# A change to a kernel

A Trainium2 kernel in Tile. Each change is traced through the code before it is run; then its result is given, and at the end why.

## The inputs

The reference program's inputs, by name, type and shape:

~~~text
x: float32 [6250, 64]
src: int32 [206250]
dst: int32 [206250]
edge_attr_16: float32 [206250, 16]
edge_attr_32: float32 [206250, 32]
L0_gnn_W1: float32 [80, 64]
L0_gnn_b1: float32 [64]
L0_gnn_Wres: float32 [64, 64]
L0_gnn_bres: float32 [64]
L1_gnn_Wq0: float32 [64, 64]
L1_gnn_bq0: float32 [64]
L1_gnn_Wk0: float32 [64, 64]
L1_gnn_bk0: float32 [64]
L1_gnn_Wv0: float32 [64, 64]
L1_gnn_bv0: float32 [64]
L1_gnn_We0: float32 [32, 64]
L1_gnn_Ws0: float32 [64, 64]
L1_gnn_bs0: float32 [64]
L1_gnn_Wq1: float32 [64, 64]
L1_gnn_bq1: float32 [64]
L1_gnn_Wk1: float32 [64, 64]
L1_gnn_bk1: float32 [64]
L1_gnn_Wv1: float32 [64, 64]
L1_gnn_bv1: float32 [64]
L1_gnn_We1: float32 [32, 64]
L1_gnn_Ws1: float32 [64, 64]
L1_gnn_bs1: float32 [64]
L1_gnn_Wq2: float32 [64, 64]
L1_gnn_bq2: float32 [64]
L1_gnn_Wk2: float32 [64, 64]
L1_gnn_bk2: float32 [64]
L1_gnn_Wv2: float32 [64, 64]
L1_gnn_bv2: float32 [64]
L1_gnn_We2: float32 [32, 64]
L1_gnn_Ws2: float32 [64, 64]
L1_gnn_bs2: float32 [64]
L1_gnn_prelu_a: float32 []
~~~

## The kernel

This version passes the check below. Parts that the changes do not touch are left out, as marked.

~~~python
from contextlib import ExitStack
import concourse.bass as bass
import concourse.tile as tile
from concourse import mybir
from concourse.masks import make_identity
from concourse._compat import with_exitstack
F32 = mybir.dt.float32
BF16 = mybir.dt.bfloat16
I32 = mybir.dt.int32
F16 = mybir.dt.float16
AF = mybir.ActivationFunctionType
OP = mybir.AluOpType
AX = mybir.AxisListType
PSUM = bass.MemoryType.PSUM
P = 128
N, E, D = 6250, 206250, 64
NB = 49
NP = NB * P
CH = 512
NCH = 404
EP = NCH * CH
T = EP // P
BIG = 1.0e30
LAYERS = 3
HEADS = (2, 2, 1)
WE = 2048
NW = EP // WE
RUN = 256
NRUN = EP // RUN
WR = WE // RUN
SG = 7
NG0 = NB // SG
CAP = (66, 46, 44, 42, 41, 41, 40, 39, 39, 38, 38, 37, 37, 37, 36, 36, 36, 35, 35, 35, 34, 34, 34, 33, 33, 33, 33,
       32, 32, 32, 31, 31, 31, 31, 30, 30, 30, 29, 29, 28, 28, 28, 27, 27, 26, 26, 25, 24, 22)
LEAST = (44, 43, 42, 41, 40, 39, 39, 38, 38, 37, 37, 37, 36, 36, 36, 35, 35, 35, 34, 34, 34, 33, 33, 33, 32, 32, 32,
         32, 31, 31, 31, 30, 30, 30, 29, 29, 29, 28, 28, 28, 27, 27, 26, 26, 25, 24, 23, 21, 0)
assert len(CAP) == len(LEAST) == NB
MAXC = max(CAP)
CAP0 = {64: 48, 32: 49}
LOW, HIGH = 20, (CAP0[64], CAP0[32])
CLS = HIGH[0] - LOW + 1 + len(HIGH)
LOOK = RUN + SG * (MAXC + 1) + 3
RMAX = (EP - LOOK) // RUN
assert CAP[1] < HIGH[0] and LEAST[-2] > LOW and RMAX * RUN + LOOK - 1 >= E
OFF = [sum(CAP[:b]) for b in range(NB + 1)]
WOFF = [sum(CAP[:b]) - sum(LEAST[:b]) for b in range(NB + 1)]
up = lambda n, k: -(-n // k) * k
G32 = [up(c, 4) // 4 for c in CAP]
GOFF = [sum(G32[:b]) for b in range(NB + 1)]
CT = 8
FIN0 = [8, 8, 8, 8, 8, 4, 3, 2]
assert sum(FIN0) == NB
G = 4
NG = NCH // G
def lanes(b, j):
    return min([p for p in CAP0 if b == 0 and j >= CAP0[p]], default=P)
def runs(values):
    out, i = [], 0
    for j in range(1, len(values) + 1):
        if j == len(values) or values[j] != values[i]:
            out.append((values[i], i, j))
            i = j
    return out
@with_exitstack
def gnn_kernel(ctx: ExitStack, tc: tile.TileContext, x, src_t, dst_t, dst_row, ea16, ea32, eaT16, eaT32, w, out):
    nc = tc.nc
    cp = ctx.enter_context(tc.tile_pool(name="const", bufs=1))
    dr = ctx.enter_context(tc.tile_pool(name="dram", bufs=1, space=bass.MemoryType.DRAM))
    tabx = dr.tile([NP, 3 * D], F32, name="tabx")
    srcs = dr.tile([EP], I32, name="srcs")
    nbad_i = cp.tile([1, 1], I32, name="nbad_i")
    w0 = cp.tile([D + 1, 2 * D], F32, name="w0")
    wl = [cp.tile([D + 1, 4 * D], F32, name=f"wl{l}") for l in range(LAYERS)]
    slope = cp.tile([P, 1], F32, name="slope")
    ident = cp.tile([P, P], F32, name="ident")
    ones = cp.tile([P, P], F32, name="ones")
    bad = cp.tile([P, 5], F32, name="bad")
    k = ctx.enter_context(Kept(tc))
    with tc.tile_pool(name="chk", bufs=1) as p, tc.tile_pool(name="chk2", bufs=2) as p2, \
            tc.tile_pool(name="n0w", bufs=2) as wp, tc.tile_pool(name="chkp", bufs=1, space=PSUM) as pp, \
            tc.tile_pool(name="n0p", bufs=2, space=PSUM) as psum:
# ... lines 82 to 92 left out
        sf = p.tile([P, T], I32, name="sf")
# ... lines 94 to 111 left out
        def iota(n, mult, pattern=None):
            i = p.tile([P, n], I32, name="iota_i", bufs=2)
            nc.gpsimd.iota(i, pattern=pattern or [[1, n]], base=0, channel_multiplier=mult)
            f = p.tile([P, n], F32, name=f"iota{n}_{mult}")
            nc.gpsimd.tensor_copy(f, i)
            return f
        node = iota(NB + 1, NB)
        nc.gpsimd.memset(ones, 1.0)
        col = iota(P, 0)
        place = iota(NB, 1, [[P, NB]])
        before = p.tile([P, P], F32, name="before")
        nc.gpsimd.memset(before, 1.0)
        nc.gpsimd.affine_select(out=before, in_=before, compare_op=OP.is_gt, fill=0.0, base=0,
                                pattern=[[1, P]], channel_multiplier=-1)
        cap = p.tile([P, NB], F32, name="cap")
        least = p.tile([P, NB], F32, name="least")
        for t, values in ((k.cap, CAP), (least, LEAST)):
            for v, i, j in runs(values):
                nc.gpsimd.memset(t[:, i:j], float(v))
        nc.gpsimd.tensor_copy(cap, k.cap)
        nc.gpsimd.memset(cap[64:, 0:1], float(CAP0[64]))
        nc.gpsimd.memset(cap[32:64, 0:1], float(CAP0[32]))
        going = p.tile([P, CLS, NB], BF16, name="going")
        nc.gpsimd.memset(going, 1.0)
        nc.gpsimd.memset(going[:, :, 0:1], 0.0)
        near = p.tile([P, NB + 1], F32, name="near")
        nc.vector.tensor_scalar(near, node, -0.5, None, op0=OP.add)
        first = p.tile([NW, WR], F32, name="first")
        nc.vector.tensor_copy(first, prev.rearrange("w (c e) -> w c e", e=RUN)[:, :, 0])
        pb = pp.tile([P, WR, P], F32, name="pb")
# ... lines 142 to 144 left out
        run = p.tile([P, NG0], F32, name="run")
        run_i = p.tile([P, NG0], I32, name="run_i")
        less = p.tile([P, NB + 1], F32, name="less")
        def count(edges, b, to, shape, dt):
            lt = p2.tile(shape, dt, name=f"lt{len(shape)}")
            nc.vector.tensor_scalar(lt, edges, node[:, b:b + 1], None, op0=OP.is_lt, op1=OP.add, accum_out=to)
        def signs(edges, b, to, shape, dt):
            lt = p2.tile(shape, dt, name=f"sg{len(shape)}")
            nc.scalar.activation(lt, edges, AF.Sign, bias=near[:, b:b + 1], scale=-1.0, accum_out=to)
        NA = 3
# ... lines 155 to 158 left out
        nc.vector.tensor_scalar(run, run, float(RMAX), None, op0=OP.min)
# ... lines 160 to 169 left out
        fall = p.tile([NW, WE], BF16, name="fall")
        nc.vector.tensor_tensor(fall, prev, cur, op=OP.is_gt)
        for t0 in range(0, T, 4 * P):
            n4 = min(4, -(-(T - t0) // P))
            ps = psum.tile([P, 4, P], F32, name="ps", tag="pr_t")
            si = wp.tile([P, 4, P], I32, name="si")
            sff = wp.tile([P, 4 * P], F32, name="sff")
# ... lines 177 to 186 left out
        for g in range(NG0):
            f = p2.tile([P, LOOK], F32, name="look_f", bufs=3)
# ... lines 189 to 198 left out
        start = p.tile([P, NB + 1], F32, name="start")
# ... lines 200 to 202 left out
        nc.vector.tensor_scalar(start, start, 0.0, float(E), op0=OP.max, op1=OP.min)
        deg = p.tile([P, NB], F32, name="deg")
        nc.vector.tensor_sub(deg, start[:, 1:], start[:, :NB])
        nc.vector.tensor_scalar(deg, deg, 0.0, float(P - 1), op0=OP.max, op1=OP.min)
        whole = p.tile([P, 2, NB], I32, name="whole")
        nc.vector.tensor_copy(whole[:, 0], start[:, :NB])
        nc.vector.scalar_tensor_tensor(whole[:, 1], node[:, :NB], float(P), deg, op0=OP.mult, op1=OP.add)
        part = p.tile([P, 2, 2, NB], I32, name="part")
        nc.vector.tensor_single_scalar(part[:, :, 0], whole, 10, op=OP.logical_shift_right)
        nc.vector.tensor_single_scalar(part[:, :, 1], whole, 1023, op=OP.bitwise_and)
        of = p.tile([P, NB, 4], F16, name="of")
        nc.vector.tensor_copy(of, part.rearrange("p v i b -> p b (v i)"))
        cls = p.tile([P, NB], F32, name="cls")
        nc.vector.tensor_scalar(cls, deg, float(LOW), float(HIGH[0]), op0=OP.max, op1=OP.min)
        for h in HIGH:
            nc.vector.scalar_tensor_tensor(cls, deg, float(h), cls, op0=OP.is_gt, op1=OP.add)
        nc.vector.tensor_scalar(cls, cls, -float(LOW), float(CLS - 1), op0=OP.add, op1=OP.min)
        oh = p.tile([P, CLS, NB], BF16, name="oh")
        nc.vector.tensor_tensor(oh, col[:, :CLS, None].to_broadcast([P, CLS, NB]),
                                cls[:, None, :].to_broadcast([P, CLS, NB]), op=OP.is_equal)
        cnt = p.tile([P, CLS], F32, name="cnt")
        nc.vector.tensor_reduce(cnt, oh, axis=AX.X, op=OP.add)
        pc = pp.tile([P, 2, CLS], F32, name="pc", tag="pc")
        nc.tensor.matmul(pc[:, 0, :], ones, cnt, start=True, stop=True)
        nc.tensor.matmul(pc[:, 1, :], before, cnt, start=True, stop=True)
        cum = p.tile([P, CLS, NB], F32, name="cum")
        flat = lambda t: t.rearrange("p c b -> p (c b)")
        nc.vector.tensor_tensor_scan(flat(cum), flat(going), flat(oh), 0.0, op0=OP.mult, op1=OP.add)
        upto = p.tile([P, CLS], F32, name="upto")
# ... lines 232 to 236 left out
        at = p.tile([P, NB], F32, name="at")
        nc.vector.tensor_reduce(at, cum.rearrange("p c b -> p b c"), axis=AX.X, op=OP.add)
        int_i = p.tile([P, NB], I32, name="int_i")
        nc.vector.tensor_copy(int_i, at)
        half_i = p.tile([P, 2, NB], I32, name="half_i")
        nc.vector.tensor_single_scalar(half_i[:, 0], int_i, 7, op=OP.logical_shift_right)
        nc.vector.tensor_single_scalar(half_i[:, 1], int_i, P - 1, op=OP.bitwise_and)
        half = p.tile([P, 2, NB], F32, name="half")
        nc.vector.tensor_copy(half, half_i)
        pperm = pp.tile([P, 4, NB], F32, name="pperm", tag="pc")
        for b0 in range(0, NB, 7):
            to = p2.tile([P, 7, P], F16, name="to")
            nc.vector.tensor_tensor(to, col[:, None, :].to_broadcast([P, 7, P]),
                                    half[:, 1, b0:b0 + 7, None].to_broadcast([P, 7, P]), op=OP.is_equal)
            blk = p2.tile([P, 7, NB], F16, name="blk")
            nc.vector.tensor_tensor(blk, col[:, None, :NB].to_broadcast([P, 7, NB]),
                                    half[:, 0, b0:b0 + 7, None].to_broadcast([P, 7, NB]), op=OP.is_equal)
            val = p2.tile([P, 7, 4, NB], F16, name="val")
# ... lines 255 to 259 left out
        join = p.tile([P, 4, NB], F32, name="join")
        nc.vector.tensor_copy(join, pperm)
        nc.vector.scalar_tensor_tensor(k.at_i, join[:, 0], 1024.0, join[:, 1], op0=OP.mult, op1=OP.add)
        both_i = p.tile([P, NB], I32, name="both_i")
# ... lines 264 to 268 left out
        wn = p.tile([D + 1, 2 * D], F32, name="wn")
        nc.gpsimd.tensor_scalar(wn[:, :D], w0[:, :D], -1.0, 0.0, op0=OP.mult, op1=OP.add)
        nc.gpsimd.tensor_add(wn[:, D:], w0[:, :D], w0[:, D:])
        LG = 7
        to_tab = tabx.rearrange("(p b) f -> p b f", b=NB)
        for g0 in range(0, NB, LG):
            g1 = g0 + LG
            n = LG
            rx = wp.tile([P, LG, 3 * D], F32, name="rx")
            xg = xs[:, g0:g1]
            m = wp.tile([P, LG], F32, name="ln_m")
            nc.vector.tensor_reduce(m[:, :n], xg, axis=AX.X, op=OP.add)
            nc.vector.tensor_scalar(m[:, :n], m[:, :n], 1.0 / D, None, op0=OP.mult)
            hn = wp.tile([P, LG, D], F32, name="hn0")
            nc.gpsimd.tensor_sub(hn[:, :n], xg, m[:, :n, None].to_broadcast([P, n, D]))
            sq = wp.tile([P, LG, D], F32, name="ln_sq")
            nc.scalar.activation(sq[:, :n], hn[:, :n], AF.Square)
            v = wp.tile([P, LG], F32, name="ln_v")
# ... lines 287 to 291 left out
            for b0 in range(0, n, 4):
                nb = min(4, n - b0)
                pt = psum.tile([D, 4 * P], F32, name="pr_t")
                for b in range(nb):
                    nc.tensor.transpose(pt[:, b * P:(b + 1) * P], hn[:, b0 + b, :], ident)
                hT = wp.tile([D + 1, 4 * P], F32, name="hT")
                nc.gpsimd.memset(hT[D:D + 1, :], 1.0)
                nc.scalar.activation(hT[:D, :nb * P], pt[:, :nb * P], AF.Relu)
                po = psum.tile([P, 4, 2 * D], F32, name="pr_o")
# ... lines 301 to 306 left out
        nc.gpsimd.memset(k.rows[:, :, 4 * D + 1:], 0.0)
        nc.vector.tensor_reduce(bad[:NW, 0:1], fall, axis=AX.X, op=OP.max)
        no = p.tile([P, 2, NB], F32, name="no")
        nc.vector.tensor_tensor(no[:, 0], k.deg, cap, op=OP.is_gt)
        nc.vector.tensor_tensor(no[:, 1], k.deg, least, op=OP.is_lt)
        nc.vector.tensor_reduce(bad[:, 1:3], no, axis=AX.X, op=OP.add)
        for b in range(NB):
            if CAP[b] > LEAST[b]:
                s = slice(WOFF[b], WOFF[b + 1])
                nc.vector.tensor_scalar(k.full[:, s], col[:, LEAST[b]:CAP[b]], k.deg[:, b:b + 1], None, op0=OP.is_lt)
# ... lines 317 to 323 left out
    with tc.tile_pool(name="nb", bufs=1) as p, tc.tile_pool(name="nbp", bufs=1, space=PSUM) as pp:
        no = p.tile([P, 2, NB], F32, name="no_loop")
# ... lines 326 to 329 left out
        pbad = pp.tile([P, 5], F32, name="pbad")
        nc.tensor.matmul(pbad, ones, bad, start=True, stop=True)
        nbad = p.tile([1, 1], F32, name="nbad")
# ... lines 333 to 339 left out
class Kept:
    def __init__(self, tc):
        self.tc = tc
    def __enter__(self):
        self.stack = ExitStack()
        tc = self.tc
        cp = self.stack.enter_context(tc.tile_pool(name="kept", bufs=1))
        dr = self.stack.enter_context(tc.tile_pool(name="kdram", bufs=1, space=bass.MemoryType.DRAM))
        t = lambda name, shape, dt=F32: cp.tile([P] + shape, dt, name=name)
        self.num, self.deg, self.cap, self.ends = (t(n, [NB]) for n in ("num", "deg", "cap", "ends"))
# ... lines 350 to 352 left out
        self.x1 = t("x1", [NB, D])
        self.rows = t("rows", [NB, 4 * D + 4])
        self.src = [t(f"src{i}", [OFF[NB]], I32) for i in range(2)]
        self.w0blk = t("w0blk", [4 * D])
        self.wblk = [t(f"wblk{l}", [4 * D]) for l in range(LAYERS)]
        self.ws = [cp.tile([D + 1, 4 * D], F32, name=f"ws{l}") for l in range(LAYERS)]
        self.ht = [cp.tile([D + 1, 4 * P], F32, name=f"ht{i}") for i in range(2)]
        self.kv = [2 * D + 4, 2 * D, 2 * D]
        self.tab = [dr.tile([NP, self.kv[l]], F32, name=f"tab{l}") for l in range(LAYERS)]
        self.ean = dr.tile([P, GOFF[NB] * P], F32, name="ean")
        self.eat = dr.tile([P, GOFF[NB] * P], F32, name="eat")
        self.scattered = {}
        return self
    def close(self):
        self.stack.close()
    def __exit__(self, *a):
        self.stack.close()
def pick(nc, out, table, idx):
    return nc.gpsimd.indirect_dma_start(out=out, out_offset=None, in_=table,
                                        in_offset=bass.IndirectOffsetOnAxis(ap=idx, axis=0))
def scatter_rows(tc, k, table, idx, rows, most):
    i = tc.nc.gpsimd.indirect_dma_start(out=table, out_offset=bass.IndirectOffsetOnAxis(ap=idx, axis=0),
                                        in_=rows, in_offset=None, bounds_check=most, oob_is_err=False)
    group = k.scattered.setdefault(most, [])
    for j in group:
        tc.declare_no_dep(i.ins, j.ins, reason="distinct rows")
    group.append(i)
def layer0(tc, ea16, ea32, ident, tabx, srcs, k):
    nc = tc.nc
    with tc.tile_pool(name="g0", bufs=4) as gp, tc.tile_pool(name="e0", bufs=2) as ep, \
            tc.tile_pool(name="w0p", bufs=2) as wp, tc.tile_pool(name="t0p", bufs=2, space=PSUM) as tp, \
            tc.tile_pool(name="e0p", bufs=2, space=PSUM) as pp, tc.tile_pool(name="m0p", bufs=1, space=PSUM) as mp:
        eps = wp.tile([P, 1], F32, name="eps", bufs=1)
# ... lines 386 to 389 left out
        GN = max(FIN0)
        first = [sum(FIN0[:g]) for g in range(len(FIN0))]
        group = [g for g, n in enumerate(FIN0) for _ in range(n)]
        def load_e(b):
            n = up(CAP[b], 8)
            t = st["e16", b] = gp.tile([P, up(MAXC, 8) * 16], F32, name="e16")
            pick(nc, t[:, :n * 16], ea16, k.at_i[:, b:b + 1])
        def load_x(b):
            g = group[b]
            if b == first[g]:
                st["rx", g] = wp.tile([P, GN, 3 * D], F32, name="rx0", bufs=3)
                st["sum", g] = wp.tile([P, GN, D], F32, name="sum")
            pick(nc, st["rx", g][:, b - first[g], :], tabx[:, :], k.num_i[:, b:b + 1])
        def load_src(b):
            pick(nc, k.src[0][:, OFF[b]:OFF[b + 1]], srcs[:, None], k.at_i[:, b:b + 1])
            nc.scalar.copy(k.ends[:, b:b + 1], k.src[0][:, OFF[b + 1] - 1:OFF[b + 1]])
        def load_ea(b):
            at = k.at_i[:, b:b + 1]
            t = gp.tile([P, max(G32) * P], F32, name="e32", bufs=3)
            pick(nc, t[:, :G32[b] * P], ea32, at)
            nc.sync.dma_start(k.ean[:, GOFF[b] * P:GOFF[b + 1] * P], t[:, :G32[b] * P])
        def messages(b):
# ... lines 412 to 415 left out
            eT = ep.tile([P, up(MAXC, 8) // 8, P], F32, name="eT")
            for i0 in range(0, n, 4):
                i1 = min(n, i0 + 4)
                ps = tp.tile([P, 4, P], F32, name="turn")
# ... lines 420 to 422 left out
            msg = ep.tile([P, MAXC, D], F32, name="msg")
            for t0 in range(0, c, 16):
                n = min(16, c - t0)
                pm = pp.tile([P, 2, 2, 4, D], F32, name="pm")
# ... lines 427 to 453 left out
        def finish(g):
# ... lines 455 to 458 left out
            c = wp.tile([P, GN], F32, name="cnt")
            nc.vector.tensor_scalar(c[:, :n], k.deg[:, bs], 1.0, None, op0=OP.max)
            nc.vector.reciprocal(c[:, :n], c[:, :n])
            h = wp.tile([P, GN, D], F32, name="h0")
            nc.vector.tensor_mul(h[:, :n], s[:, :n], wide(c))
            nc.vector.tensor_add(h[:, :n], h[:, :n], rx[:, :n, D:2 * D])
            for b in range(b0, b0 + n):
                if LEAST[b] == 0:
                    alone = wp.tile([P, 1], F32, name="alone")
# ... lines 468 to 472 left out
            m = wp.tile([P, GN], F32, name="m0")
# ... lines 474 to 476 left out
            sq = wp.tile([P, GN, D], F32, name="sq", bufs=1)
            nc.vector.tensor_mul(sq[:, :n], h[:, :n], h[:, :n])
            v = wp.tile([P, GN], F32, name="v0")
# ... lines 480 to 483 left out
            for i0 in range(0, n, 4):
                i1 = min(n, i0 + 4)
                pt = mp.tile([D, 4 * P], F32, name="pt")
# ... lines 487 to 490 left out
                for i in range(i0, i1, 2):
                    m = min(2, i1 - i)
                    po = mp.tile([P, 2, 4 * D], F32, name="po")
# ... lines 494 to 496 left out
                    nc.scalar.copy(k.rows[:, b0 + i:b0 + i + m, :4 * D], po[:, :m])
        def put(b):
            scatter_rows(tc, k, k.tab[0][:, :], k.num_i[:, b:b + 1], k.rows[:, b, 2 * D:], NP - 1)
        ends = {first[g] + FIN0[g] - 1: g for g in range(len(FIN0))}
        wait = []
        with tc.manual_schedule(engines={mybir.EngineType.Pool}):
# ... lines 503 to 505 left out
            for b in range(NB):
                old = [r for r, at in wait if at <= b - 2][:2]
                wait = wait[len(old):]
                if b + 3 < NB:
                    load_e(b + 3)
# ... lines 511 to 523 left out
        for r, _ in wait:
            put(r)
def attention(tc, l, out, ident, slope, k):
    nc = tc.nc
    H = HEADS[l]
    C = D // H
    final = l == LAYERS - 1
    KV = k.kv[l]
    with tc.tile_pool(name=f"g{l + 1}", bufs=2) as gp, tc.tile_pool(name=f"e{l + 1}", bufs=3) as ep, \
            tc.tile_pool(name=f"w{l + 1}", bufs=2) as wp, tc.tile_pool(name=f"p{l + 1}", bufs=3, space=PSUM) as pp, \
            tc.tile_pool(name=f"s{l + 1}", bufs=2, space=PSUM) as sp, \
            tc.tile_pool(name=f"m{l + 1}", bufs=1, space=PSUM) as mp:
        idx = k.src[min(l, 1)]
        chunks = [[(t, min(CT, CAP[b] - t)) for t in range(0, CAP[b], CT)] for b in range(NB)]
        kvs, eas, late = {}, {}, {}
        def fetch(b):
            for t0, n in chunks[b]:
                kv = kvs[b, t0] = ep.tile([P, CT, KV], F32, name="kv", bufs=15 if l == 0 else 18)
                if lanes(b, t0 + n - 1) < P:
                    nc.vector.memset(kv, 0.0)
                for j in range(n):
                    o = OFF[b] + t0 + j
                    if o + 1 < OFF[b + 1]:
                        r = lanes(b, t0 + j)
                        pick(nc, kv[:r, j, :], k.tab[l][:, :], idx[:r, o:o + 1])
        def load(b):
            g = slice(GOFF[b] * P, GOFF[b + 1] * P)
            t = eas[b] = gp.tile([P, max(G32), P], F32, name="ea")
            flat = t.rearrange("p g n -> p (g n)")[:, :G32[b] * P]
            nc.sync.dma_start(flat, (k.ean if l == 0 else k.eat)[:, g])
        def turn(b):
            t = eas[b]
            o = gp.tile([P, max(G32), P], F32, name="eaT")
            for i0 in range(0, G32[b], 4):
                i1 = min(G32[b], i0 + 4)
                ps = mp.tile([P, 4, P], F32, name="turn")
                for i in range(i0, i1):
                    nc.tensor.transpose(ps[:, i - i0, :], t[:, i, :], ident)
                nc.scalar.copy(o[:, i0:i1], ps[:, :i1 - i0])
            nc.sync.dma_start(k.eat[:, GOFF[b] * P:GOFF[b + 1] * P],
                              o.rearrange("p g n -> p (g n)")[:, :G32[b] * P])
            eas[b] = o
        def process(b):
# ... lines 567 to 571 left out
            more = sp.tile([P, D + 2 * MAXC], F32, name="more")
# ... lines 573 to 576 left out
            al = wp.tile([P, 2, MAXC], F32, name="al")
            for t0, n in chunks[b]:
                kv = kvs[b, t0]
                pe = pp.tile([P, CT, D], F32, name="pe")
                for g in range(-(-n // 4)):
                    nc.tensor.matmul(pe[:, 4 * g:4 * g + 4].rearrange("p j f -> p (j f)"), ea[:, t0 // 4 + g, :],
                                     k.wblk[l], start=True, stop=True)
                m = n - (t0 + n == c)
                if m:
                    if l == 0:
                        nc.vector.tensor_copy(k.src[1][:, OFF[b] + t0:OFF[b] + t0 + m], kv[:, :m, 2 * D])
                    nc.vector.tensor_add(pair(kv[:, :m, :2 * D]), pair(kv[:, :m, :2 * D]),
                                         pe[:, :m, None, :].to_broadcast([P, m, 2, D]))
                if m < n:
                    nc.vector.tensor_add(pair(kv[:, m:n, :2 * D]), pair(own[:, None, 2 * D:4 * D]),
                                         pe[:, m:n, None, :].to_broadcast([P, 1, 2, D]))
                prod = wp.tile([P, CT, D], F32, name="prod")
                nc.vector.tensor_mul(prod[:, :n], kv[:, :n, :D], q[:, None, :].to_broadcast([P, n, D]))
                nc.vector.tensor_reduce(al[:, :H, t0:t0 + n].rearrange("p h j -> p j h"),
                                        prod[:, :n].rearrange("p j (h c) -> p j h c", h=H), axis=AX.X, op=OP.add)
# ... lines 597 to 601 left out
            m = wp.tile([P, 2], F32, name="m")
# ... lines 603 to 607 left out
            s = wp.tile([P, 2], F32, name="s")
# ... lines 609 to 611 left out
            some = wp.tile([P, -(-MAXC // CT), D], F32, name="some")
# ... lines 613 to 620 left out
            o = wp.tile([P, D], F32, name="o")
            nc.vector.tensor_reduce(o, some[:, :len(chunks[b])].rearrange("p i f -> p f i"), axis=AX.X, op=OP.add)
            hn = wp.tile([P, D], F32, name="hn", bufs=4)
# ... lines 624 to 626 left out
            if not final:
                neg = wp.tile([P, D], F32, name="neg")
                nc.vector.tensor_scalar(neg, hn, 0.0, slope[:, 0:1], op0=OP.min, op1=OP.mult)
                nc.vector.scalar_tensor_tensor(hn, hn, 0.0, neg, op0=OP.max, op1=OP.add)
                pt = mp.tile([D, P], F32, name="pt")
# ... lines 632 to 634 left out
                po = mp.tile([P, 4 * D], F32, name="po")
# ... lines 636 to 638 left out
            else:
                nc.vector.tensor_add(hn, hn, k.x1[:, b])
                late[b] = hn
        def put(b):
            if b in late:
                scatter_rows(tc, k, out, k.num_i[:, b:b + 1], late.pop(b), N - 1)
        load(0)
        fetch(0)
        for b in range(NB):
            if b + 1 < NB:
                load(b + 1)
                fetch(b + 1)
            put(b - 2)
            process(b)
        put(NB - 2)
        put(NB - 1)
@with_exitstack
def general(ctx: ExitStack, tc, x, src_t, dst_t, dst_row, ea16, ea32, eaT16, eaT32, w, out, ident, w0, wl, slope, k):
    nc = tc.nc
    cp = ctx.enter_context(tc.tile_pool(name="gconst", bufs=1))
    dr = ctx.enter_context(tc.tile_pool(name="gdram", bufs=1, space=bass.MemoryType.DRAM))
    qs = dr.tile([EP, D], F32, name="qs")
    res0 = dr.tile([EP, D], F32, name="res0")
    res = dr.tile([EP, D + 2], F32, name="res")
    kvt = dr.tile([NP, 2 * D], F32, name="kvt")
    ns = dr.tile([EP, 1], F32, name="ns")
    es16 = dr.tile([16, EP], F32, name="es16")
    es32 = dr.tile([32, EP], F32, name="es32")
    order = dr.tile([EP, 2], I32, name="order")
    sel = cp.tile([P, D + 2], F32, name="sel")
# ... lines 669 to 671 left out
    hsum = {1: cp.tile([D, P], F32, name="hsum1"), 2: cp.tile([D, P], F32, name="hsum2")}
# ... lines 673 to 677 left out
    w0e = cp.tile([16, D], F32, name="w0e")
    nc.sync.dma_start(w0e, w["L0_gnn_W1"][D:, :])
    wle = []
    for l in range(LAYERS):
        te = cp.tile([32, 2 * D], F32, name=f"wle{l}")
# ... lines 683 to 689 left out
    deg = cp.tile([P, NB], F32, name="deg")
    starti = cp.tile([P, NB], I32, name="starti")
    flagi = cp.tile([P, NB], I32, name="flagi")
    endi = cp.tile([P, NB], I32, name="endi")
    with tc.tile_pool(name="hist", bufs=2) as hp, tc.tile_pool(name="hist1", bufs=1) as h1, \
            tc.tile_pool(name="histp", bufs=1, space=PSUM) as pp:
        io_i = h1.tile([P, P], I32, name="io_i")
        nc.gpsimd.iota(io_i, pattern=[[1, P]], base=0, channel_multiplier=0)
        io = h1.tile([P, P], BF16, name="io")
        nc.vector.tensor_copy(io, io_i)
        dsti = h1.tile([P, T], I32, name="dsti")
# ... lines 701 to 703 left out
        lo_i = h1.tile([P, T], I32, name="lo_i")
        hi_i = h1.tile([P, T], I32, name="hi_i")
        lo = h1.tile([P, T], BF16, name="lo")
        hi = h1.tile([P, T], BF16, name="hi")
# ... lines 708 to 711 left out
        cnt = pp.tile([P, NB], F32, name="cnt")
        TB = 16
        for t0 in range(0, T, TB):
            ol = hp.tile([P, TB, P], BF16, name="ol")
            oh = hp.tile([P, TB, NB], BF16, name="oh")
# ... lines 717 to 723 left out
        upto = h1.tile([P, P], F32, name="upto")
# ... lines 725 to 727 left out
        ones = h1.tile([P, P], F32, name="ones")
        nc.gpsimd.memset(ones, 1.0)
        pin = pp.tile([P, NB], F32, name="pin")
        nc.tensor.matmul(pin, upto, deg, start=True, stop=True)
        ptot = pp.tile([P, NB], F32, name="ptot")
        nc.tensor.matmul(ptot, ones, deg, start=True, stop=True)
        tot = h1.tile([P, NB], F32, name="tot")
        nc.vector.tensor_copy(tot, ptot)
        cum = h1.tile([P, NB], F32, name="cum")
        nc.vector.tensor_tensor_scan(cum, ones[:, :NB], tot, 0.0, op0=OP.mult, op1=OP.add)
        incl = h1.tile([P, NB], F32, name="incl")
        nc.vector.tensor_sub(incl, cum, tot)
        nc.vector.tensor_add(incl, incl, pin)
        none = h1.tile([P, NB], F32, name="none")
        nc.vector.tensor_scalar(none, deg, 0.0, float(1 << 22), op0=OP.is_equal, op1=OP.mult)
        first = h1.tile([P, NB], F32, name="first")
        nc.vector.tensor_sub(first, incl, deg)
        last = h1.tile([P, NB], F32, name="last")
        nc.vector.tensor_scalar(last, incl, -1.0, None, op0=OP.add)
        nc.vector.tensor_scalar(last, last, 0.0, None, op0=OP.max)
        for pos, dest, plain in ((first, starti, flagi), (last, endi, None)):
            at = h1.tile([P, NB], F32, name="at", bufs=2)
            nc.vector.tensor_add(at, pos, none)
            ai = h1.tile([P, NB], I32, name="ai", bufs=2)
# ... lines 752 to 754 left out
            a, b, c = (h1.tile([P, NB], I32, name=f"bits{k}", bufs=2) for k in range(3))
# ... lines 756 to 760 left out
        nsone = h1.tile([P, T], F32, name="nsone")
        nc.vector.memset(nsone, 1.0)
        nc.sync.dma_start(ns.rearrange("(p t) o -> p (t o)", p=P), nsone)
        zc = h1.tile([P, G * 4 * D], F32, name="zc")
# ... lines 765 to 768 left out
        falls = h1.tile([P, T], I32, name="falls")
        after = h1.tile([P, T], I32, name="after")
        nc.sync.dma_start(falls, dst_row[:EP].rearrange("(p t) -> p t", p=P))
        nc.sync.dma_start(after, dst_row[1:].rearrange("(p t) -> p t", p=P))
        fallen = h1.tile([P, T], F32, name="fallen")
        nc.vector.tensor_tensor(fallen, falls, after, op=OP.is_gt)
        nfall = h1.tile([P, 1], F32, name="nfall")
        nc.vector.tensor_reduce(nfall, fallen, axis=AX.X, op=OP.add)
        pfall = pp.tile([P, 1], F32, name="pfall")
        nc.tensor.matmul(pfall, ones, nfall, start=True, stop=True)
        unsorted = h1.tile([P, 1], I32, name="unsorted")
# ... lines 780 to 782 left out
    def layernorm_relu(pool, src, dest):
        m = pool.tile([P, NB], F32, name="ln_m")
        nc.vector.tensor_reduce(m, src, axis=AX.X, op=OP.add)
        nc.vector.tensor_scalar(m, m, 1.0 / D, None, op0=OP.mult)
        nc.vector.tensor_sub(dest, src, m[:, :, None].to_broadcast([P, NB, D]))
        sq = pool.tile([P, NB, D], F32, name="ln_sq")
        nc.vector.tensor_mul(sq, dest, dest)
        v = pool.tile([P, NB], F32, name="ln_v")
# ... lines 791 to 796 left out
    def project(pool, psum, h, wt, width, dest):
        for b0 in range(0, NB, 4):
            nb = min(4, NB - b0)
            pt = psum.tile([D, 4 * P], F32, name="pr_t")
            for b in range(nb):
                nc.tensor.transpose(pt[:, b * P:(b + 1) * P], h[:, b0 + b, :], ident)
            hT = pool.tile([D + 1, 4 * P], F32, name="hT", bufs=3)
            nc.vector.memset(hT[D:D + 1, :], 1.0)
            nc.vector.tensor_copy(hT[:D, :nb * P], pt[:, :nb * P])
            for b in range(nb):
                po = psum.tile([P, 4 * D], F32, name="pr_o")
# ... lines 808 to 810 left out
    with tc.tile_pool(name="n0", bufs=1) as pool:
        ar = pool.tile([P, NB, 2 * D], F32, name="ar")
        with tc.tile_pool(name="n0p", bufs=2, space=PSUM) as psum:
# ... lines 814 to 817 left out
        got = pool.tile([P, NB, D], F32, name="got0")
        nc.vector.memset(got, 0.0)
        gather(tc, res0, endi, lambda b: got[:, b, :])
        r = pool.tile([P, NB], F32, name="rdeg")
        nc.vector.tensor_scalar(r, deg, 1.0, None, op0=OP.max)
# ... lines 823 to 828 left out
    for l in range(LAYERS):
        with tc.tile_pool(name=f"n{l + 1}", bufs=1) as pool:
            pr = pool.tile([P, NB, 4 * D], F32, name="pr")
            with tc.tile_pool(name=f"n{l + 1}p", bufs=2, space=PSUM) as psum:
# ... lines 833 to 837 left out
        with tc.tile_pool(name=f"m{l + 1}", bufs=1) as pool:
            got = pool.tile([P, NB, D + 2], F32, name="got")
# ... lines 840 to 842 left out
            s = pool.tile([P, NB, 2], F32, name="s")
            nc.vector.tensor_scalar(s, got[:, :, D:], 1e-16, None, op0=OP.add)
            nc.vector.reciprocal(s, s)
            o = pool.tile([P, NB, D], F32, name="o")
# ... lines 847 to 850 left out
            if l < LAYERS - 1:
                neg = pool.tile([P, NB, D], F32, name="neg")
# ... lines 853 to 859 left out
def sort_edges(tc, dsti, lo_i, hi_i, first, srci, ea16, ea32, es16, es32, order, ident):
    nc = tc.nc
    U = 4
    with tc.tile_pool(name="s1", bufs=1) as sp1, tc.tile_pool(name="s2", bufs=2) as sp, \
            tc.tile_pool(name="s1p", bufs=1, space=PSUM) as pp:
        eid = sp1.tile([P, T], I32, name="eid")
        nc.gpsimd.iota(eid, pattern=[[P, T]], base=0, channel_multiplier=1)
        col_i = sp1.tile([P, P], I32, name="col_i")
        nc.gpsimd.iota(col_i, pattern=[[1, P]], base=0, channel_multiplier=0)
        col = sp1.tile([P, P], F32, name="col")
        nc.vector.tensor_copy(col, col_i)
        earlier = sp1.tile([P, P], F32, name="earlier")
# ... lines 872 to 874 left out
        free = sp1.tile([P, NB], F32, name="free")
        nc.vector.tensor_copy(free, first)
        with tc.For_i(0, T, U) as t0:
            dst, lo, hi = (sp.tile([P, U], F32, name=n) for n in ("s_dst", "s_lo", "s_hi"))
            for dest, of in ((dst, dsti), (lo, lo_i), (hi, hi_i)):
                nc.vector.tensor_copy(dest, of[:, bass.ds(t0, U)])
            row = sp.tile([P, U, 2], I32, name="s_row")
            nc.vector.tensor_copy(row[:, :, 0], srci[:, bass.ds(t0, U)])
            nc.vector.tensor_copy(row[:, :, 1], eid[:, bass.ds(t0, U)])
            place = sp.tile([P, U], F32, name="s_place")
            for u in range(U):
                is_lo = sp.tile([P, P], F32, name="is_lo")
                nc.vector.tensor_scalar(is_lo, col, lo[:, u:u + 1], None, op0=OP.is_equal)
                is_hi = sp.tile([P, NB], F32, name="is_hi")
                nc.vector.tensor_scalar(is_hi, col[:, :NB], hi[:, u:u + 1], None, op0=OP.is_equal)
                pt = pp.tile([P, P], F32, name="s_t")
                nc.tensor.transpose(pt, is_lo, ident)
                lo_is = sp.tile([P, P], F32, name="lo_is")
                nc.scalar.copy(lo_is, pt)
                pd = pp.tile([P, P], F32, name="s_d")
                nc.tensor.transpose(pd, dst[:, u:u + 1].to_broadcast([P, P]), ident)
                same = sp.tile([P, P], F32, name="same")
                nc.vector.scalar_tensor_tensor(same, pd, dst[:, u:u + 1], earlier, op0=OP.is_equal, op1=OP.mult)
                rank = sp.tile([P, 1], F32, name="s_rank")
                nc.vector.tensor_reduce(rank, same, axis=AX.X, op=OP.add)
                pb = pp.tile([P, NB], F32, name="s_b")
                nc.tensor.matmul(pb, lo_is, free, start=True, stop=True)
                at = sp.tile([P, NB], F32, name="s_at")
                nc.vector.tensor_mul(at, is_hi, pb)
                base = sp.tile([P, 1], F32, name="s_base")
                nc.vector.tensor_reduce(base, at, axis=AX.X, op=OP.add)
                nc.vector.tensor_add(place[:, u:u + 1], base, rank)
                pn = pp.tile([P, NB], F32, name="s_n")
                nc.tensor.matmul(pn, is_lo, is_hi, start=True, stop=True)
                nc.vector.tensor_add(free, free, pn)
            place_i = sp.tile([P, U], I32, name="place_i")
# ... lines 911 to 915 left out
        with tc.For_i(0, T, U) as t0:
            row = sp.tile([P, U, 2], I32, name="o_row")
            nc.sync.dma_start(row, order[bass.ds(t0 * P, U * P), :].rearrange("(t p) c -> p t c", p=P))
            nc.vector.tensor_copy(srci[:, bass.ds(t0, U)], row[:, :, 0])
            at = sp.tile([P, U], I32, name="o_at")
            nc.vector.tensor_copy(at, row[:, :, 1])
            for k, ea, es, tag in ((16, ea16, es16, "s_t"), (32, ea32, es32, "s_d")):
                pe = pp.tile([k, U * P], F32, name=f"o_p{k}", tag=tag)
                for u in range(U):
                    got = sp.tile([P, k], F32, name=f"o_g{k}", bufs=4)
# ... lines 926 to 930 left out
                o = sp.tile([k, U * P], F32, name=f"o_e{k}")
                nc.scalar.copy(o, pe)
                nc.scalar.dma_start(es[:, bass.ds(t0 * P, U * P)], o)
def scatter(tc, table, idx, rows):
    nc = tc.nc
    done = []
    for b in range(NB):
        i = nc.gpsimd.indirect_dma_start(
            out=table[:, :], out_offset=bass.IndirectOffsetOnAxis(ap=idx[:, b:b + 1], axis=0),
            in_=rows(b), in_offset=None, bounds_check=EP - 1, oob_is_err=False)
        for j in done:
            tc.declare_no_dep(i.ins, j.ins, reason="distinct rows")
        done.append(i)
def gather(tc, table, idx, rows):
    nc = tc.nc
    for b in range(NB):
        nc.gpsimd.indirect_dma_start(
            out=rows(b), out_offset=None, in_=table[:, :],
            in_offset=bass.IndirectOffsetOnAxis(ap=idx[:, b:b + 1], axis=0),
            bounds_check=EP - 1, oob_is_err=False)
def flags(nc, pool, ns, c, n):
    t = pool.tile([n, CH], F32, name="ns", bufs=5)
    nc.sync.dma_start(t, ns[c * CH:(c + 1) * CH, :].rearrange("e o -> o e").to_broadcast([n, CH]))
    return t
def rows4(table, c):
    return table[c * CH:(c + 1) * CH, :].rearrange("(p j) f -> p (j f)", p=P)
def edges0(tc, qs, ns, eaT, res0, we, ident):
    nc = tc.nc
    with tc.tile_pool(name="g0", bufs=2) as gp, tc.tile_pool(name="e0", bufs=3) as ep, \
            tc.tile_pool(name="e0p", bufs=2, space=PSUM) as pp:
        loaded, st = {}, {}
        def load(g):
            ea = gp.tile([16, G * CH], F32, name="ea0")
            nc.sync.dma_start(ea, eaT[:, g * G * CH:(g + 1) * G * CH])
            q = gp.tile([P, G, 4 * D], F32, name="q0")
            nc.sync.dma_start(q, qs[g * G * CH:(g + 1) * G * CH, :].rearrange("(c p j) f -> p c (j f)", p=P, j=4))
            loaded[g] = ea, q
        def front(c):
# ... lines 969 to 976 left out
            pe = pp.tile([D, CH], F32, name="pe0")
            nc.tensor.matmul(pe, we, ea[:, cs], start=True, stop=True)
            pq = pp.tile([D, CH], F32, name="pq0")
            for j in range(4):
                nc.tensor.transpose(pq[:, j * P:(j + 1) * P], q[:, k, j * D:(j + 1) * D], ident)
            a = ep.tile([D, CH], F32, name="a0")
            nc.vector.tensor_tensor_scan(a, nb, pq, 0.0 if c == 0 else st["a", c - 1][:, CH - 1:CH],
                                         op0=OP.mult, op1=OP.add)
            msg = ep.tile([D, CH], F32, name="msg")
# ... lines 986 to 989 left out
        def back(c):
            acc = ep.tile([D, CH], F32, name="acc0")
            nc.vector.tensor_tensor_scan(acc, st.pop(("nb", c)), st.pop(("msg", c)),
                                         0.0 if c == 0 else st["acc", c - 1][:, CH - 1:CH],
                                         op0=OP.mult, op1=OP.add)
            st["acc", c] = acc
            po = pp.tile([P, 4 * D], F32, name="po0")
            for j in range(4):
                nc.tensor.transpose(po[:, j * D:(j + 1) * D], acc[:, j * P:(j + 1) * P], ident[:D, :D])
            o = ep.tile([P, 4 * D], F32, name="o0")
            nc.scalar.copy(o, po)
            nc.scalar.dma_start(rows4(res0, c), o)
# ... lines 1002 to 1009 left out
def edges(tc, qs, ns, kvt, srci, eaT, res, we, hsum, sel, ident):
    nc = tc.nc
    with tc.tile_pool(name="g", bufs=2) as gp, tc.tile_pool(name="e", bufs=3) as ep, \
            tc.tile_pool(name="ep3", bufs=3, space=PSUM) as pp3, tc.tile_pool(name="ep2", bufs=2, space=PSUM) as pp2, \
            tc.tile_pool(name="ep1", bufs=1, space=PSUM) as pp1:
        loaded, kvg, st = {}, {}, {}
        def load(g):
            ea = gp.tile([32, G * CH], F32, name="ea")
            nc.sync.dma_start(ea, eaT[:, g * G * CH:(g + 1) * G * CH])
            q = gp.tile([P, G, 4 * D], F32, name="q")
            nc.sync.dma_start(q, qs[g * G * CH:(g + 1) * G * CH, :].rearrange("(c p j) f -> p c (j f)", p=P, j=4))
            loaded[g] = ea, q
        def fetch(c):
            t = ep.tile([P, 4, 2 * D], F32, name="kvg", bufs=6)
            for j in range(4):
                nc.gpsimd.indirect_dma_start(
                    out=t[:, j, :], out_offset=None, in_=kvt[:, :],
                    in_offset=bass.IndirectOffsetOnAxis(ap=srci[:, 4 * c + j:4 * c + j + 1], axis=0))
            kvg[c] = t
        def front(c):
# ... lines 1030 to 1040 left out
            pq = pp2.tile([D, CH], F32, name="pq")
            for j in range(4):
                nc.tensor.transpose(pq[:, j * P:(j + 1) * P], q[:, k, j * D:(j + 1) * D], ident)
            pkv = pp3.tile([P, CH], F32, name="pkv")
# ... lines 1045 to 1047 left out
            qx = ep.tile([D, CH], F32, name="qx")
            nc.vector.tensor_tensor_scan(qx, nb[:D, :], pq, 0.0 if c == 0 else st["qx", c - 1][:, CH - 1:CH],
                                         op0=OP.mult, op1=OP.add)
            prod = ep.tile([D, CH], F32, name="prod", bufs=2)
            nc.vector.tensor_mul(prod, qx, pkv[:D, :])
            bias = ep.tile([P, CH], F32, name="bias")
            nc.scalar.activation(bias, nb, AF.Copy, bias=-BIG, scale=BIG)
            st["qx", c], st["kv", c], st["prod", c], st["bias", c] = qx, pkv, prod, bias
        def mid(c):
            pa = pp2.tile([P, CH], F32, name="pa")
            nc.tensor.matmul(pa, hsum, st.pop(("prod", c)), start=True, stop=True)
            m = ep.tile([P, CH + 1], F32, name="m")
# ... lines 1060 to 1065 left out
            z = ep.tile([P, 2, CH], F32, name="z")
# ... lines 1067 to 1071 left out
        def back(c):
            z, pkv = st.pop(("z", c)), st.pop(("kv", c))
            nc.vector.tensor_mul(z[D:, 1, :], z[D:, 1, :], pkv[D:, :])
            acc = ep.tile([P, CH], F32, name="acc")
# ... lines 1076 to 1079 left out
            po = pp1.tile([P, 4 * (D + 2)], F32, name="po")
# ... lines 1081 to 1083 left out
            o = ep.tile([P, 4 * (D + 2)], F32, name="o")
# ... lines 1085 to 1098 left out
_W = ["L0_gnn_W1", "L0_gnn_b1", "L0_gnn_Wres", "L0_gnn_bres"] + [
    f"L1_gnn_{s}{l}" for l in range(LAYERS) for s in ("Wq", "bq", "Wk", "bk", "Wv", "bv", "We", "Ws", "bs")
] + ["L1_gnn_prelu_a"]
def kernel(**inputs):
# ... lines 1103 to 1107 left out
    def given(name, a):
        a = np.ascontiguousarray(a)
        arrays[f"in_{name}_dram"] = a
        return nc.dram_tensor(f"in_{name}_dram", a.shape, mybir.dt.from_np(a.dtype), kind="ExternalInput").ap()
    def padded(a, n, value=0):
        a = np.asarray(a)
        return np.concatenate([a, np.full((n - len(a),) + a.shape[1:], value, a.dtype)])
    def by_tile(a):
        return a.reshape(T, P).T
# ... lines 1117 to 1120 left out
    ea = [padded(inputs["edge_attr_16"], EP), padded(inputs["edge_attr_32"], EP)]
# ... lines 1122 to 1124 left out
    out = nc.dram_tensor("out_0_dram", (N, D), F32, kind="ExternalOutput").ap()
# ... lines 1126 to 1130 left out
~~~

## The check

Each version is built for the chip and then run in the instruction-level simulator with its race detector on. The run must end, and the outputs must be finite and agree with the reference within bounds. A version can fail by a data race, a semaphore race, a deadlock, NaN or inf, wrong values, a read of memory that it has not written, or a refusal by the build. The simulator fills memory that was never written with NaN and refuses most reads of bytes that still belong to an earlier tile. Tile gives a tile its slot at its first write; tiles of one tag take their slots in the order in which the code first writes them, while other ready work may be reordered; a deadlock over slots is found when the kernel is built. The race detector takes semaphore waits and drains, with what follows from them, as order. Queue order serves between TensorE's matmuls and transposes, except in the row-tile case below; on another engine it does not order a compute instruction's write after an earlier compute instruction's read, whatever the distance. It also counts as data races, when nothing orders them, two engines on one PSUM bank and 32-partition quadrant, reads included; two matmuls from different row tiles of one tiling mode into one bank and quadrant; and two Pool instructions in which different Q7 cores both read or both write the same 16 partitions, the cores being counted from each operand's start partition. A wait on an engine's compute instruction covers its earlier compute instructions. Most reads of SBUF or PSUM bytes last written under another tensor's name are refused, padding included.

## Change 1, to the kernel above

~~~diff
--- before.py
+++ after.py
@@ -36,9 +36,11 @@
          32, 31, 31, 31, 30, 30, 30, 29, 29, 29, 28, 28, 28, 27, 27, 26, 26, 25, 24, 23, 21, 0)
 assert len(CAP) == len(LEAST) == NB
 MAXC = max(CAP)
-CAP0 = {64: 48, 32: 49}
-LOW, HIGH = 20, (CAP0[64], CAP0[32])
-CLS = HIGH[0] - LOW + 1 + len(HIGH)
+OWN0 = 49
+SHARE = OWN0 + CAP[-1] - 2
+NOVER = CAP[0] - 1 - OWN0
+LOW, HIGH = 20, (OWN0, OWN0 + 1)
+CLS = HIGH[0] - LOW + 2 + len(HIGH)
 LOOK = RUN + SG * (MAXC + 1) + 3
 RMAX = (EP - LOOK) // RUN
 assert CAP[1] < HIGH[0] and LEAST[-2] > LOW and RMAX * RUN + LOOK - 1 >= E
@@ -52,8 +54,6 @@
 assert sum(FIN0) == NB
 G = 4
 NG = NCH // G
-def lanes(b, j):
-    return min([p for p in CAP0 if b == 0 and j >= CAP0[p]], default=P)
 def runs(values):
     out, i = [], 0
     for j in range(1, len(values) + 1):
@@ -123,14 +123,10 @@
         nc.gpsimd.memset(before, 1.0)
         nc.gpsimd.affine_select(out=before, in_=before, compare_op=OP.is_gt, fill=0.0, base=0,
                                 pattern=[[1, P]], channel_multiplier=-1)
-        cap = p.tile([P, NB], F32, name="cap")
         least = p.tile([P, NB], F32, name="least")
         for t, values in ((k.cap, CAP), (least, LEAST)):
             for v, i, j in runs(values):
                 nc.gpsimd.memset(t[:, i:j], float(v))
-        nc.gpsimd.tensor_copy(cap, k.cap)
-        nc.gpsimd.memset(cap[64:, 0:1], float(CAP0[64]))
-        nc.gpsimd.memset(cap[32:64, 0:1], float(CAP0[32]))
         going = p.tile([P, CLS, NB], BF16, name="going")
         nc.gpsimd.memset(going, 1.0)
         nc.gpsimd.memset(going[:, :, 0:1], 0.0)
@@ -216,6 +212,7 @@
         nc.vector.tensor_scalar(cls, deg, float(LOW), float(HIGH[0]), op0=OP.max, op1=OP.min)
         for h in HIGH:
             nc.vector.scalar_tensor_tensor(cls, deg, float(h), cls, op0=OP.is_gt, op1=OP.add)
+        nc.vector.scalar_tensor_tensor(cls, deg, 0.0, cls, op0=OP.is_gt, op1=OP.add)
         nc.vector.tensor_scalar(cls, cls, -float(LOW), float(CLS - 1), op0=OP.add, op1=OP.min)
         oh = p.tile([P, CLS, NB], BF16, name="oh")
         nc.vector.tensor_tensor(oh, col[:, :CLS, None].to_broadcast([P, CLS, NB]),
@@ -243,6 +240,10 @@
         nc.vector.tensor_single_scalar(half_i[:, 1], int_i, P - 1, op=OP.bitwise_and)
         half = p.tile([P, 2, NB], F32, name="half")
         nc.vector.tensor_copy(half, half_i)
+        turned = p.tile([P, NB], F32, name="turned")
+        nc.vector.tensor_scalar(turned, half[:, 1], -2.0, float(P - 1), op0=OP.mult, op1=OP.add)
+        nc.vector.scalar_tensor_tensor(turned, half[:, 0], float(NB - 1), turned, op0=OP.is_equal, op1=OP.mult)
+        nc.vector.tensor_add(half[:, 1], half[:, 1], turned)
         pperm = pp.tile([P, 4, NB], F32, name="pperm", tag="pc")
         for b0 in range(0, NB, 7):
             to = p2.tile([P, 7, P], F16, name="to")
@@ -307,9 +308,16 @@
         nc.gpsimd.memset(k.rows[:, :, 4 * D + 1:], 0.0)
         nc.vector.tensor_reduce(bad[:NW, 0:1], fall, axis=AX.X, op=OP.max)
         no = p.tile([P, 2, NB], F32, name="no")
-        nc.vector.tensor_tensor(no[:, 0], k.deg, cap, op=OP.is_gt)
+        nc.vector.tensor_tensor(no[:, 0], k.deg, k.cap, op=OP.is_gt)
         nc.vector.tensor_tensor(no[:, 1], k.deg, least, op=OP.is_lt)
         nc.vector.tensor_reduce(bad[:, 1:3], no, axis=AX.X, op=OP.add)
+        over = p.tile([P, 2], F32, name="over")
+        nc.vector.tensor_scalar(over[:, 0:1], k.deg[:, 0:1], float(CAP[0] - 1), -float(OWN0), op0=OP.min, op1=OP.add)
+        nc.vector.tensor_scalar(over[:, 1:2], k.deg[:, NB - 1:], float(CAP[-1] - 1), None, op0=OP.min)
+        nc.vector.tensor_add(over[:, 1:2], over[:, 1:2], over[:, 0:1])
+        nc.vector.tensor_scalar(over[:, 1:2], over[:, 1:2], float(CAP[-1] - 1), None, op0=OP.is_gt)
+        nc.vector.scalar_tensor_tensor(bad[:, 4:5], over[:, 0:1], 0.0, over[:, 1:2], op0=OP.is_gt, op1=OP.mult)
+        nc.vector.tensor_scalar(k.over, col[:, OWN0:CAP[0] - 1], k.deg[:, 0:1], None, op0=OP.is_lt)
         for b in range(NB):
             if CAP[b] > LEAST[b]:
                 s = slice(WOFF[b], WOFF[b + 1])
@@ -350,6 +358,8 @@
         self.num_i, self.at_i = t("num_i", [NB], I32), t("at_i", [NB], I32)
         self.full = t("full", [WOFF[NB]])
         self.lack = t("lack", [WOFF[NB]])
+        self.over = t("over", [NOVER])
+        self.shared = t("shared", [NOVER])
         self.x1 = t("x1", [NB, D])
         self.rows = t("rows", [NB, 4 * D + 4])
         self.src = [t(f"src{i}", [OFF[NB]], I32) for i in range(2)]
@@ -523,6 +533,14 @@
                     wait += [(r, b) for r in range(first[g], first[g] + FIN0[g])]
         for r, _ in wait:
             put(r)
+        share(nc, k)
+def share(nc, k):
+    a = k.src[0][:, OFF[0] + OWN0:OFF[0] + CAP[0] - 1]
+    b = k.src[0][:, OFF[NB - 1]:OFF[NB]][:, SHARE - OWN0:SHARE - (CAP[0] - 1):-1]
+    d = k.shared
+    nc.vector.tensor_sub(d, a, b)
+    nc.vector.tensor_mul(d, d, k.over)
+    nc.vector.tensor_add(b, b, d)
 def attention(tc, l, out, ident, slope, k):
     nc = tc.nc
     H = HEADS[l]
@@ -539,13 +557,19 @@
         def fetch(b):
             for t0, n in chunks[b]:
                 kv = kvs[b, t0] = ep.tile([P, CT, KV], F32, name="kv", bufs=15 if l == 0 else 18)
-                if lanes(b, t0 + n - 1) < P:
-                    nc.vector.memset(kv, 0.0)
-                for j in range(n):
+                for j in range(own_tiles(b, t0, n)):
                     o = OFF[b] + t0 + j
-                    if o + 1 < OFF[b + 1]:
-                        r = lanes(b, t0 + j)
-                        pick(nc, kv[:r, j, :], k.tab[l][:, :], idx[:r, o:o + 1])
+                    pick(nc, kv[:, j, :], k.tab[l][:, :], idx[:, o:o + 1])
+        def own_tiles(b, t0, n):
+            return max(0, min(n, (OWN0 if b == 0 else CAP[b] - 1) - t0))
+        def shared(t0, n):
+            out, t = [], max(t0, OWN0)
+            while t < min(t0 + n, CAP[0] - 1):
+                c, i = divmod(SHARE - t, CT)
+                u = min(t0 + n, CAP[0] - 1, t + i + 1)
+                out.append((t - t0, u - t0, kvs[NB - 1, c * CT][:, i - (u - t) + 1:i + 1, :2 * D][:, ::-1]))
+                t = u
+            return out
         def load(b):
             g = slice(GOFF[b] * P, GOFF[b + 1] * P)
             t = eas[b] = gp.tile([P, max(G32), P], F32, name="ea")
@@ -581,15 +605,18 @@
                 for g in range(-(-n // 4)):
                     nc.tensor.matmul(pe[:, 4 * g:4 * g + 4].rearrange("p j f -> p (j f)"), ea[:, t0 // 4 + g, :],
                                      k.wblk[l], start=True, stop=True)
-                m = n - (t0 + n == c)
+                m = own_tiles(b, t0, n)
                 if m:
                     if l == 0:
                         nc.vector.tensor_copy(k.src[1][:, OFF[b] + t0:OFF[b] + t0 + m], kv[:, :m, 2 * D])
                     nc.vector.tensor_add(pair(kv[:, :m, :2 * D]), pair(kv[:, :m, :2 * D]),
                                          pe[:, :m, None, :].to_broadcast([P, m, 2, D]))
-                if m < n:
-                    nc.vector.tensor_add(pair(kv[:, m:n, :2 * D]), pair(own[:, None, 2 * D:4 * D]),
-                                         pe[:, m:n, None, :].to_broadcast([P, 1, 2, D]))
+                for i, j, rows in shared(t0, n) if b == 0 else []:
+                    nc.vector.tensor_add(pair(kv[:, i:j, :2 * D]), pair(rows),
+                                         pe[:, i:j, None, :].to_broadcast([P, j - i, 2, D]))
+                if t0 + n == c:
+                    nc.vector.tensor_add(pair(kv[:, n - 1:n, :2 * D]), pair(own[:, None, 2 * D:4 * D]),
+                                         pe[:, n - 1:n, None, :].to_broadcast([P, 1, 2, D]))
                 prod = wp.tile([P, CT, D], F32, name="prod")
                 nc.vector.tensor_mul(prod[:, :n], kv[:, :n, :D], q[:, None, :].to_broadcast([P, n, D]))
                 nc.vector.tensor_reduce(al[:, :H, t0:t0 + n].rearrange("p h j -> p j h"),
@@ -642,16 +669,20 @@
         def put(b):
             if b in late:
                 scatter_rows(tc, k, out, k.num_i[:, b:b + 1], late.pop(b), N - 1)
-        load(0)
-        fetch(0)
-        for b in range(NB):
-            if b + 1 < NB:
-                load(b + 1)
-                fetch(b + 1)
-            put(b - 2)
+        order = [0, NB - 1] + list(range(1, NB - 1))
+        for b in order[:2]:
+            load(b)
+            fetch(b)
+        for i, b in enumerate(order):
+            if i and i + 1 < NB:
+                load(order[i + 1])
+            if i and i + 1 < NB:
+                fetch(order[i + 1])
+            if i > 1:
+                put(order[i - 2])
             process(b)
-        put(NB - 2)
-        put(NB - 1)
+        put(order[-2])
+        put(order[-1])
 @with_exitstack
 def general(ctx: ExitStack, tc, x, src_t, dst_t, dst_row, ea16, ea32, eaT16, eaT32, w, out, ident, w0, wl, slope, k):
     nc = tc.nc
~~~

### Trace

1. Hunks in diff order.
 - Constants: `OWN0=49`, `SHARE=49+22-2=69`, `NOVER=66-1-49=16`, `HIGH=(49,50)`, `CLS=49-20+2+2=33` (it was 31).
 - `lanes` removed; the `cap` tile and its three Pool writes removed.
 - `cls` gains a `deg > 0` term.
 - `turned` mirrors the lane number of nodes placed in block 48.
 - `no[:, 0]` compares with `k.cap`; `over` is written to `bad[:, 4:5]`; `k.over` is filled.
 - `Kept` gains `over` and `shared`, [P,16] each.
 - `share` rewrites part of `k.src[0]` after layer 0.
 - `fetch` gathers `own_tiles` columns on all lanes; `shared` lists slices of block 48's `kv`.
 - `process` takes three sources for `kv`.
 - The block order becomes 0, 48, 1, ..., 47.

2. Classes. Degree 0 gives 20+0-20=0; 1 to 20 give 1; 49 gives 49+1-20=30; 50 gives 31; 51 and more give 52-20=32. `CLS-1` is 32, so all 33 classes have a column. The asserts hold: 46 < 49 and 21 > 20. `oh`, `going`, `cum` and `cnt` all take their size from `CLS`. `pc` is [P,2,33], 264 bytes, within one bank. Lines 232 to 236 are left out, but this shape is symbolic in all that is printed.

3. Does the mirror stay a permutation? `turned = (127 - 2*h1) * (h0 == 48)`, then `half[:,1] += turned`: in block 48 h1 becomes 127-h1, elsewhere it is unchanged. Both are integers under 128, exact in fp32. `to` and `blk` read `half` after the add and in the same program order. The 6272-6250=22 pad nodes, degree 0 and class 0, sort last and now lie on lanes 0 to 21, opposite the largest nodes of block 0.

4. Is each remaining lane with an overflow able to borrow? The passing caps allowed a degree over 49 only on lanes below 32. Nodes of degree 51 or more come first, then those of degree 50. Lanes from 22 meet block 48 nodes, whose low classes hold degree at most 20; an overflow of 1 fits with 20 in the 21 own slots. Where it does not fit, `over[:, 1:2]` becomes 1 and `bad[:, 4:5]` flags it. Whether lines 326 to 329 also write column 4 cannot be seen; if so, only that flag would be affected, not a case where the borrowing fits.

5. The slot arithmetic of `share`. `a` is columns 49 to 64 of block 0; `b` is `20:4:-1`, columns 20 to 5 of block 48: 16 each, equal to `NOVER`. `d=(a-b)*over`, `b+=d` gives `a` where `t < deg`, else `b`. Sources are node numbers, far below 2^24, so the fp32 arithmetic that the Trainium skill states for VectorE is exact. Column 21, the one `k.ends` takes, is untouched. `k.over` is written from `col` and `k.deg` before its pool closes, and `k.shared` by the subtraction.

6. Do borrowed slots collide with block 48's own? A node with degree d uses slots 0 to d-1 (21 being `own`). Overflow v uses slots 20 down to 21-v. Collision needs d+v > 21, which is the flagged condition.

7. Slices from `shared`.
 - Chunk t0=48, n=8: t=49, divmod(20,8)=(2,4), u=54, slice 0:5 reversed, tiles 20..16. Then t=54, 15 gives (1,7), u=56, slice 6:8 reversed, tiles 15,14.
 - Chunk 56: t=56, 13 gives (1,5), u=62, slice 0:6; t=62, 7 gives (0,7), u=64, slice 6:8.
 - Chunk 64, n=2: t=64, 5 gives (0,5), u=65, slice 5:6; then `own` at n-1=1.
 Every column of the chunks is written in `:2*D` before `prod` reads `:D`.

8. Is block 48's `kv` written and still raw then? `fetch(48)` writes columns 0..7, 0..7 and 0..4 (own 5 of 6), tiles 0 to 20, on all 128 lanes. `process(0)` comes first in the order and `process(48)` adds `pe` in place afterwards; Tile tracks that write after read as a dependency, so the DVE queue need not be relied on.

9. Slots of tag `kv`, 15 buffers for l=0. First writes: block 0 chunks 0 to 48 in `fetch(0)`, 7 tiles; block 48, 3 tiles; then in `process(0)` chunks 56 and 64, 2 tiles. Total 12 before any reuse. At i=1 `fetch(1)` writes 6: three free slots, and three from block 0, finished by `process(0)`, which is earlier in code. At i=2 `fetch(2)` follows `process(48)`: live are 6 of block 1 plus 6. Could a late first write block in a middle trip? Blocks 4 and 5, CAP 41, have a sixth chunk of one column first written in `process`: 5+6+1=12 at most, within 15. No cycle; 18 buffers are easier still.

10. Tag `ea`, 2 buffers: load(0), load(48), `process(0)`, then `load(1)` takes the slot of block 0. `hn` has 4 buffers and `put(order[i-2])` precedes `process(order[i])`, so at most three are held. The tail puts the last two; all 49 are scattered.

11. `k.src[1]`. For l=0, block 48 copies columns 0 to 20 from `kv[..., 2D]`, so it carries the shared sources. Block 0 writes only 0 to 48, and later layers fetch only those. Columns 49 to 64 are neither written nor read. No NaN arises there.

12. Masks. Block 0 has `full` for slots 44 to 65, so a slot from 49 to 64 with `t >= deg` is lacking and holds finite rows of block 48. Block 48 has LEAST 0, so every borrowed slot there is governed by its own `deg`. How `lack` is applied is in left-out lines, unchanged by the diff.

13. Operand rules. Each new add has one PSUM input (`pe`) and one SBUF input, starting at partition 0. Negative steps are in the free dimension only; the Trainium skill lists step ±1 among DVE access forms. How the builder slices `::-1` is not shown.

14. Space: `Kept` grows by 128 bytes a partition and `chk` by under 2 KiB in printed tiles; the total cannot be formed.

15. Weighing: no fault found. The riskiest new access is `process(0)` reading block 48's `kv` tiles; `for b in order[:2]` with its `fetch(b)` closes it. What remains uncertain is the builder's handling of reversed slices and left-out uses of `bad`. The forecast is a pass.

Verdict before the run: it passes the check (chance of passing: 77 in 100).

### Result

The version passed the check. It also gave the right result on a Trainium2 chip.

## Why change 1 passed

A near version deadlocked:

~~~text
DeadlockException: Deadlock detected!
Tile more_4648 (needed by I-4649, InstTensorCopy from kernel.py::598) is waiting for a slot of tag 'more' (without tag= or offset=, a tile's tag is its name) of pool 's1' (bufs=2); all of that tag's slots are held by more_4298, more_4431.
Tile turn_4875 (needed by I-4876, InstMatmult from kernel.py::585) is waiting for a slot of tag 'turn' (without tag= or offset=, a tile's tag is its name) of pool 'm1' (bufs=1); all of that tag's slots are held by turn_4869.
[cut]
~~~

From that version to this one:

~~~diff
--- before.py
+++ after.py
@@ -677,6 +677,6 @@
             if i and i + 1 < NB:
                 load(order[i + 1])
-            if i != 1 and max(i + 1, 2) < NB:
-                fetch(order[max(i + 1, 2)])
+            if i and i + 1 < NB:
+                fetch(order[i + 1])
             if i > 1:
                 put(order[i - 2])
~~~

The place most easily broken is the `kv` slots in the first layer, `bufs=15 if l == 0 else 18`. Block 0 owns 49 columns, so `fetch(0)` first writes 7 chunks; `fetch(48)` writes 3. The chunks at 56 and 64 are all borrowed or own, so they get their slots only in `process(0)`: 12 in all. `if i and i + 1 < NB:` with `fetch(order[i + 1])` holds back the 6 tiles of block 1 until `process(0)` stands earlier in the code. They then take three free slots and three that block 0 frees.

The near version skipped `i == 1` and at `i == 0` ran `fetch(order[max(i + 1, 2)])`, that is `fetch(1)`, before `process(0)`. That asks for 7 + 3 + 6 = 16 of 15 slots, with block 0's last two tiles queued behind by tag order; block 0 cannot finish and free a slot without them. Layers with 18 buffers would just fit 18.

The rule, tiles of one tag first written in code order, comes from the check. The message names pool `s1`, hence `l == 0`, with both `more` slots held, likely by blocks 0 and 48. The printed part does not name `kv`; that link follows from the count and the differing lines. The build stopped there, so nothing reached a chip.

The trace in hindsight. The forecast was right. Step 9 decided it: it counted 12 slots before any reuse and had `fetch(1)` wait for block 0's tiles, released by an earlier `process(0)`. One count in it holds as a bound but is not reached: "5+6+1=12 at most" for blocks 4 and 5. The blocks after them, CAP 41 and 40, have five chunks written by `fetch`, so the sum is 5+5+1=11.

The pass settles the doubt in step 13 over how the builder takes `::-1`. For the tested input no wrong value came of the left-out lines of steps 2, 4 and 12, but the pass does not show whether column 4 of `bad` is written again. Step 4's claim on the low classes of block 48 rested on the input's degrees, which are not printed. Step 13's "Each new add has one PSUM input" holds only for the adds in `process`; the new `tensor_add` calls in `share`, on `half` and on `over` take two SBUF inputs, all starting at partition 0, so no operand rule is broken.

To carry over. When a change moves prefetches or leaves some tiles of a tag to be first written in the consumer, count that tag's first writes in code order, late ones included, up to the point where the earliest holder can finish, and compare with `bufs` in each layer.
